# A change to a kernel

A Trainium2 kernel in raw Bass. Each change is traced through the code before it is run; then its result is given, and at the end why.

## The inputs

From the reference program:

~~~python
kernel_name = 'mk_adaln_d1_jaxref_r4_d2d41f'
~~~

The reference program's inputs, by name, type and shape:

~~~text
L0_attn_X: float32 [4, 512, 512]
L0_attn_W_in: float32 [512, 1536]
L0_attn_b_in: float32 [1536]
L0_attn_W_out: float32 [512, 512]
L0_attn_b_out: float32 [512]
L0_attn_gamma: float32 [512]
L0_attn_beta: float32 [512]
L0_ffn_W_up: float32 [512, 512]
L0_ffn_W_down: float32 [512, 512]
L0_ffn_W_gate: float32 [8, 512]
L0_ffn_W_expert: float32 [512, 512]
L0_c: float32 [4, 512]
L0_wmod: float32 [512, 3072]
~~~

## The kernel

This version passes the check below. Parts that the changes do not touch are left out, as marked.

~~~python
import concourse.bass as bass
from concourse import mybir
from contextlib import ExitStack
P = 128
B, S, D = 4, 512, 512
NT = S // P
NC = D // P
ROT = D // 4
NE = 8
NCOMP = 6
EPS = 1e-5
MIN_GATE = 0.25
IDENTITY_WEIGHT = 0.5
COL_GAMMA, COL_BETA, COL_BQ, COL_C, COL_WG = 0, NC, 2 * NC, 3 * NC, 3 * NC + NC * B
# ... lines 15 to 22 left out
MOD_BANK, MODT_BANK = 4, 5
D_BANKS = (4, 5)
T_BANKS = (6, 7)
SUM_BANK = 6
SMALL_BANK = 7
def build(nc, X, cols, ident, rot, w, wmod, brow, out):
# ... lines 29 to 34 left out
    x_batch = X.rearrange("b (t p) d -> b p t d", p=P)
    out_batch = out.rearrange("b (t p) d -> b p t d", p=P)
    ROW_CA, ROW_SA, ROW_GA, ROW_GB = range(4)
    mod_rows = nc.dram_tensor("mod_rows", (4, B, D), f32, kind="Internal").ap()
    ctx = ExitStack()
    with ctx:
        def sb(name, shape, dt=f32):
            return ctx.enter_context(nc.sbuf_tensor(name, shape, dt))
        def sem(name):
            return ctx.enter_context(nc.semaphore(name))
# ... lines 45 to 47 left out
        stage = sb("stage", [P, 2, NC * D])
# ... lines 49 to 52 left out
        xs = sb("xs", [P, B * NT * D])
# ... lines 54 to 57 left out
        gate_bc = sb("gate_bc", [P, B * D])
        bkv_bc = sb("bkv_bc", [P, 2, D])
        bo_bc = sb("bo_bc", [P, D])
        rot_sb = sb("rot_sb", [P, NT, 2 * ROT])
        v_sb = sb("v_sb", [P, 2, D])
        es = v_sb
# ... lines 64 to 83 stand in the diff
        xmv = sb("xmv", [P, NT, 2])
        xve = sb("xve", [P, NT])
        xrs = sb("xrs", [P, NT])
# ... lines 87 to 98 left out
        lgt = prod[0:2 * NE, 0:S]
        lg2 = sb("lg2", [P, NT, 2 * NE])
        sc_t = lg2[:, 0:3, :]
# ... lines 102 to 107 left out
        trw = sb("trw", [P, NT, 2])
        rsum = sb("rsum", [P, NT])
        ps = ctx.enter_context(nc.psum_tensor("ps", [P, 8, 512], f32))
        col_in = sem("col_in")
        const_in = sem("const_in")
        x_in = sem("x_in")
        x0_in = [sem(f"x0_in{i}") for i in range(2)]
        wm_in = [sem(f"wm_in{i}") for i in range(NCOMP)]
        ca_w = [sem(f"ca_w{k}") for k in range(NC)]
        sa_w = [sem(f"sa_w{k}") for k in range(NC)]
        wkv_in = [[sem(f"wkv_in{k}{i}") for i in range(2)] for k in range(NC)]
        w_in = [sem(f"w_in{i}") for i in range(7)]
        row_out = sem("row_out")
        ca_in = sem("ca_in")
        ga_in = sem("ga_in")
        gb_in = [sem(f"gb_in{b}") for b in range(B)]
        cst = sem("cst")
        c_exp = sem("c_exp")
        c_steps = sem("c_steps")
        wg_hi_s = sem("wg_hi_s")
        mod_ps = sem("mod_ps")
        mod_sb = sem("mod_sb")
        mod_row_s = sem("mod_row_s")
# ... lines 131 to 134 left out
        whi = sem("whi")
        wlo = sem("wlo")
        wlo_q = sem("wlo_q")
# ... lines 138 to 141 left out
        abs_s = sem("abs_s")
        gate_out = sem("gate_out")
# ... lines 144 to 149 stand in the diff
        xn_s = sem("xn_s")
        scaled0_s = sem("scaled0_s")
# ... lines 152 to 181 left out
        def x_slot(b):
            return xs[:, b * NT * D:(b + 1) * NT * D]
# ... lines 184 to 187 left out
        def before_on_pair(b, t):
            n = b * NT + t
            while n > 0:
                n -= 1
                if kv_pair(n // NT, n % NT) == kv_pair(b, t):
                    return n
            return None
        N_CONST = 3 * 16
# ... lines 196 to 203 stand in the diff
            for k in range(NC):
                sp.dma_start(x_slot(2)[:, k * D:(k + 1) * D], wmod[1][:, k * D:(k + 1) * D]).then_inc(ca_w[k], 16)
            for i in range(2):
                sp.dma_start(x_slot(0)[:, 2 * i * D:2 * (i + 1) * D].rearrange("p (t d) -> p t d", t=2),
                             x_batch[0][:, 2 * i:2 * i + 2, :]).then_inc(x0_in[i], 16)
            for k in range(NC):
                sp.dma_start(x_slot(3)[:, k * D:(k + 1) * D], wmod[0][:, k * D:(k + 1) * D]).then_inc(sa_w[k], 16)
            sp.dma_start(idn[:], ident).then_inc(ident_in, 16)
# ... lines 212 to 220 stand in the diff
                if b > 1:
                    sp.wait_ge(x_in, (b - 1) * 16)
                sp.dma_start(x_slot(b).rearrange("p (t d) -> p t d", t=NT), x_batch[b]).then_inc(x_in, 16)
            def load_modulation(b):
                sp.wait_ge(h1_s, b * NT)
                sp.dma_start(ca_bc[:], mod_rows[ROW_CA, b:b + 1, :].to_broadcast([P, D])).then_inc(ca_in, 16)
                sp.dma_start(sa_bc[:], mod_rows[ROW_SA, b:b + 1, :].to_broadcast([P, D])).then_inc(ca_in, 16)
            def load_gate_b(b):
                sp.wait_ge(x2_dve, b * 2 + 2)
# ... lines 230 to 248 stand in the diff
            sp.dma_start(mod_rows[ROW_GB], gate_rows[32:32 + B, :]).then_inc(gate_out, 16)
            sp.wait_ge(gate_out, 32)
            for b in range(B):
# ... lines 252 to 260 stand in the diff
            load_modulation(2)
            load_modulation(3)
# ... lines 263 to 265 left out
            sp.dma_start(w_raw[6], w[6]).then_inc(w_in[6], 16)
            load_gate_b(B - 1)
            for i in range((B - 1) * NT):
                sp.wait_ge(out_s, i + 1)
                sp.dma_start(out_rows[i], xs[:, i * D:(i + 1) * D]).then_inc(out_dma, 16)
            for i, (t, part, _) in enumerate(LAST_PARTS):
                sp.wait_ge(last_out, i + 1)
                sp.dma_start(out_rows[(B - 1) * NT + t][:, part], xs[:, tok(B - 1, t)][:, part]).then_inc(out_dma, 16)
            sp.wait_ge(out_dma, ((B - 1) * NT + len(LAST_PARTS)) * 16)
        @block.gpsimd
        def _(pool):
            def power(dst, src, n, s):
                nc.gpsimd.tensor_tensor(dst, src, expo[:, 0:n], ALU.pow).then_inc(s, 1)
# ... lines 279 to 283 left out
            def rstd_h(g, t0, n):
                pool.wait_ge(hve_s, g * NT + t0 + n)
                wait(pool, z_s, g * NT)
                nc.gpsimd.tensor_tensor(hrs[:, t0:t0 + n], hve[:, t0:t0 + n], expo[:, 0:n], ALU.pow).then_inc(hrs_s, n)
            def low_chunk(i, k, s):
                nc.gpsimd.tensor_tensor(w_lo[:, W_ORDER[i], k, :], w_raw[i][:, k * D:(k + 1) * D],
                                        w_hi[:, W_ORDER[i], k, :].bitcast(f32), ALU.subtract).then_inc(s, 1)
            def low_part(i, hi_ready, counts, s):
                for k in range(NC):
                    pool.wait_ge(hi_ready, counts[k])
                    low_chunk(i, k, s)
# ... lines 295 to 300 stand in the diff
                wait(pool, wgt_s, n - 1)
                power(rnm[:, t % 2, :], nsq[:, t % 2, :], 2, rnm_s)
                pool.wait_ge(rnm_s, n + 1)
                wait(pool, kacc, n - 1)
                nc.gpsimd.tensor_tensor(wgt[:, t % 2:t % 2 + 1], rnm[:, t % 2, 0:1], rnm[:, t % 2, 1:2],
                                        ALU.mult).then_inc(wgt_s, 1)
            def x2_out(b, t):
                pool.wait_ge(o_y, b * NT + t + 1)
                h = h_row_of(b, t)
                nc.gpsimd.tensor_tensor(h, h, gate_bc[:, b * D:(b + 1) * D], ALU.mult).then_inc(og_pool, 1)
                pool.wait_ge(og_pool, b * 2 + t - 1)
                nc.gpsimd.tensor_tensor(xs[:, tok(b, t)], xs[:, tok(b, t)], h, ALU.add).then_inc(x2_pool, 1)
            def base(g, t):
                pool.wait_ge(z_s, g * NT + t + 1)
                h = h_row_of(g, t)
                nc.gpsimd.tensor_tensor(h, h, bo_bc[:], ALU.add).then_inc(base_s, 1)
            def scale_rows(g, t):
                pool.wait_ge(xn_s, (g - 1) * NT + t + 1)
                if g >= 2:
                    pool.wait_ge(x2_dve if t < 2 else x2_pool, (g - 2) * 2 + t % 2 + 1)
                if t == 0:
                    pool.wait_ge(ca_in, g * 32)
                nc.gpsimd.tensor_tensor(h_row_of(g, t), z[:, t, :], ca_bc[:], ALU.mult).then_inc(scaled_s, 1)
            def attention(b):
                if b == 0:
# ... lines 326 to 339 stand in the diff
                    if b < B - 1:
                        scale_rows(b + 1, 0)
                        scale_rows(b + 1, 1)
                    if b == 1:
                        pool.wait_ge(ga_in, B * 16)
                    x2_out(b - 1, 2)
                    x2_out(b - 1, 3)
                    if b < B - 1:
                        scale_rows(b + 1, 2)
                        scale_rows(b + 1, 3)
# ... lines 350 to 352 left out
                    rstd_h(b + 1, 0, NT)
                    weight(b, 2)
                    weight(b, 3)
                pool.wait_ge(afold, b * 3 + 3)
                if b == 0:
                    pool.wait_ge(const_in, N_CONST)
                    pool.wait_ge(wlo_out, NC)
                    for t in range(NT):
                        base(0, t)
                if b < B - 1:
                    for t in range(NT):
# ... lines 364 to 382 stand in the diff
            x2_out(B - 1, 2)
            x2_out(B - 1, 3)
            low_part(6, whi, (5,) * NC, wlo_down)
            for g in range(B + 2, 2 * B):
                rstd_h(g, 0, NT)
        @block.scalar
        def _(act):
            def split_hi(i):
                act.wait_ge(w_in[i], 16)
                if i in (4, 5):
                    act.wait_ge(kv_ps, B * NT)
                if i == 6:
                    act.wait_ge(q_ps, B * NC)
                nc.scalar.activation(w_hi[:, W_ORDER[i]].rearrange("p k n -> p (k n)"), w_raw[i], ACT.Copy).then_inc(whi, 1)
            def norm_sums(b, t):
                n = b * NT + t
                wait(act, rnm_s, n - 1)
                k_rows, v_rows = ps[:, kv_pair(b, t)[0], :], v_sb[:, t % 2, :]
                for i, (src, ready) in enumerate(((k_rows, kb_s), (v_rows, kv_sb))):
# ... lines 402 to 405 left out
            def split_hi_kv(i, k):
                act.wait_ge(wkv_in[k][i], 16)
                nc.scalar.activation(w_hi[:, W_ORDER[i], k, :], w_raw[i][:, k * D:(k + 1) * D],
                                     ACT.Copy).then_inc(whi_v if i else whi_k, 1)
            def t0_evac(t):
                act.wait_ge(t_ps, t + 1)
                bank = ps[:, T_BANKS[t % 2], :]
                for c in range(NC):
                    part = bank[:, c * P:(c + 1) * P]
                    nc.scalar.activation(part, part, ACT.Identity, bias=col[:, COL_BETA + c:COL_BETA + c + 1],
                                         scale=col[:, COL_GAMMA + c:COL_GAMMA + c + 1]).then_inc(t0_full, 1)
# ... lines 417 to 419 left out
            def x_sums(g):
                act.wait_ge(x_in, g * 16)
                for t in range(NT):
                    wait(act, xsum_s, (g - 2) * 2 * NT + t)
                    nc.scalar.activation(xjunk[:], xs[:, tok(g, t)], ACT.Identity,
                                         accum_out=xsum[:, t:t + 1]).then_inc(xsum_s, 1)
            def x_squares(g):
                act.wait_ge(xmn_s, g - 1)
                for t in range(NT):
                    act.wait_ge(xsum_s, (g - 2) * 2 * NT + NT + t)
                    nc.scalar.activation(xjunk[:], xs[:, tok(g, t)], ACT.Square, bias=xmn[:, t:t + 1],
                                         accum_out=xss[:, t:t + 1]).then_inc(xsum_s, 1)
            def normalise_x(g):
                wait(act, t_ps, g * NC)
                act.wait_ge(xnm_s, g)
                for t in range(NT):
                    nc.scalar.activation(z[:, t, :], xs[:, tok(g, t)], ACT.Identity, bias=xnm[:, t:t + 1],
                                         scale=xrs[:, t:t + 1]).then_inc(xn_s, 1)
            def normalise(g, t0, n):
# ... lines 439 to 441 left out
                for t in range(t0, t0 + n):
                    src = h_row_of(g, t) if g < B else xs[:, tok(g - B, t)]
                    nc.scalar.activation(z[:, t, :], src, ACT.Identity, bias=hnm[:, t:t + 1],
                                         scale=hrs[:, t:t + 1]).then_inc(z_s, 1)
            def t_evac(g, c):
# ... lines 447 to 449 left out
                if g >= B:
                    j = (g - B) * NC + c
                    scale, bias = cb_col[:, j:j + 1], sb_col[:, j:j + 1]
                else:
                    scale, bias = col[:, COL_GAMMA + c:COL_GAMMA + c + 1], col[:, COL_BETA + c:COL_BETA + c + 1]
                nc.scalar.activation(whole, whole, ACT.Identity, bias=bias, scale=scale).then_inc(t_full, 1)
                act.wait_ge(t_full, n + 1 - NC)
                nc.scalar.activation(t_hi[:, g % 2, c, :], whole, ACT.Copy).then_inc(t_his, 1)
            def q_evac(b, c):
# ... lines 459 to 463 left out
                nc.scalar.activation(whole, whole, ACT.Identity,
                                     bias=ab_col[:, c:c + 1], scale=a_col[:, c:c + 1]).then_inc(q_full, 1)
                act.wait_ge(q_full, n + 1)
                nc.scalar.activation(g_hi[:, c, :], whole, ACT.Copy).then_inc(q_his, 1)
# ... lines 468 to 470 left out
            def e_evac(b, t):
# ... lines 472 to 475 left out
                    act.wait_ge(eg_s, 2 * (t - 2) + 2)
                else:
# ... lines 478 to 509 stand in the diff
                norm_sums(b, 3)
                if b == B - 1:
                    split_hi(5)
                for c in range(NC):
                    t_evac(b + 1, c)
                if b + 2 < B:
                    normalise_x(b + 2)
            act.wait_ge(col_in, 16)
# ... lines 518 to 540 stand in the diff
                act.wait_ge(lg_ps, b + 1)
                nc.scalar.activation(lgt, ps[0:2 * NE, SMALL_BANK, :], ACT.Copy).then_inc(lg_t, 1)
# ... lines 543 to 547 left out
                if not last:
                    normalise(b + B + 1, 0, NT)
                for c in range(NC):
                    if not last:
                        t_evac(b + B + 1, c)
                    if c % 2 or last:
                        e_evac(b, c // 2 if not last else c)
                if not last:
                    e_evac(b, 2)
                    e_evac(b, 3)
            split_hi(4)
# ... lines 559 to 564 left out
        def _(dve):
# ... lines 566 to 571 left out
            def split_lo_out(k):
                dve.wait_ge(whi, 2)
                v.tensor_tensor(w_lo[:, WO, k, :], w_raw[3][:, k * D:(k + 1) * D],
                                w_hi[:, WO, k, :].bitcast(f32), ALU.subtract).then_inc(wlo_out, 1)
            def x_stats(g):
                dve.wait_ge(x_in, g * 16)
                for t in range(NT):
                    v.bn_stats(xst[:, t, :], xs[:, tok(g, t)]).then_inc(xst_s, 1)
            def x_aggr(g):
                for t in range(NT):
                    dve.wait_ge(xst_s, g * NT + t + 1)
                    v.bn_aggr(xmv[:, t, :], xst[:, t, :]).then_inc(xmv_s, 1)
                dve.wait_ge(xmv_s, g * NT + NT)
                v.tensor_scalar(xve[:], xmv[:, :, 1], EPS, None, ALU.add).then_inc(xve_s, 1)
            def x_mean(g):
                dve.wait_ge(xsum_s, (g - 2) * 2 * NT + NT)
                v.tensor_scalar(xmn[:], xsum[:], -1.0 / D, None, ALU.mult).then_inc(xmn_s, 1)
            def x_var(g):
                dve.wait_ge(xsum_s, (g - 1) * 2 * NT)
                v.tensor_scalar(xve[:], xss[:], 1.0 / D, EPS, ALU.mult, ALU.add).then_inc(xve_s, 1)
# ... lines 592 to 599 left out
            def h_row(g, t):
                n = g * NT + t
                h = h_row_of(g, t)
                dve.wait_ge(scaled_s, n + 1 - NT)
                if t == 0:
                    dve.wait_ge(ca_in, g * 32)
                v.tensor_tensor(h, h, sa_bc[:], ALU.add).then_inc(h1_s, 1)
            def h_stats(g, t):
                dve.wait_ge(h1_s, g * NT + t + 1)
                v.bn_stats(hst[:, t, :], h_row_of(g, t)).then_inc(hst_s, 1)
# ... lines 610 to 614 left out
            def h_aggr(g, t0, n):
                for t in range(t0, t0 + n):
                    dve.wait_ge(hst_s, g * NT + t + 1)
                    v.bn_aggr(hmv[:, t, :], hst[:, t, :]).then_inc(hmv_s, 1)
                dve.wait_ge(hmv_s, g * NT + t0 + n)
                v.tensor_scalar(hve[:, t0:t0 + n], hmv[:, t0:t0 + n, 1], EPS, None, ALU.add).then_inc(hve_s, n)
            def h_shift(g, t0, n):
                dve.wait_ge(hrs_s, g * NT + t0 + n)
                v.scalar_tensor_tensor(hnm[:, t0:t0 + n], hmv[:, t0:t0 + n, 0], -1.0, hrs[:, t0:t0 + n],
                                       ALU.mult, ALU.mult).then_inc(hnm_s, n)
            def t0_split(t):
                dve.wait_ge(t_his, t + 1)
                at = slice(t * P, (t + 1) * P)
                v.tensor_tensor(t_lo[:, 0, :, at], ps[:, T_BANKS[t % 2], :].rearrange("p (c s) -> p c s", c=NC),
                                t_hi[:, 0, :, at].bitcast(f32), ALU.subtract).then_inc(t_los, 1)
            def t_split(g, c):
                dve.wait_ge(t_his, g * NC + c + 1)
                v.tensor_tensor(t_lo[:, g % 2, c, :], ps[:, T_BANKS[c % 2], :], t_hi[:, g % 2, c, :].bitcast(f32),
                                ALU.subtract).then_inc(t_los, 1)
            def kv_rows(b, t):
                n = b * NT + t
                k_bank, v_bank = kv_pair(b, t)
                dve.wait_ge(kv_ps, n + 1)
                v.tensor_tensor(ps[:, k_bank, :], ps[:, k_bank, :], bkv_bc[:, 0, :], ALU.add).then_inc(kb_s, 1)
                wait(dve, nsq_s, (n - 1) * 2)
                v.tensor_tensor(v_sb[:, t % 2, :], ps[:, v_bank, :], bkv_bc[:, 1, :], ALU.add).then_inc(kv_sb, 1)
# ... lines 641 to 668 left out
            def a_pairs(b):
# ... lines 670 to 675 left out
            def a_evac(b):
                dve.wait_ge(a_ps, b + 1)
                v.tensor_scalar(a_col[:], ps[:, SUM_BANK, 0:NC], 1.0 - IDENTITY_WEIGHT, IDENTITY_WEIGHT,
                                ALU.mult, ALU.add).then_inc(a_sb, 1)
                dve.wait_ge(a_sb, b + 1)
                v.tensor_tensor(ab_col[:], a_col[:], col[:, COL_BQ:COL_BQ + NC], ALU.mult).then_inc(ab_sb, 1)
            def q_split(b, c):
                dve.wait_ge(q_his, b * NC + c + 1)
                v.tensor_tensor(g_lo[:, c, :], ps[:, Q_BANKS[c], :], g_hi[:, c, :].bitcast(f32),
                                ALU.subtract).then_inc(q_los, 1)
            def o_evac(b, t):
# ... lines 687 to 690 left out
                v.tensor_tensor(h, ps[:, O_BANKS[t], :], h, ALU.add).then_inc(o_y, 1)
            def x2_out(b, t):
                dve.wait_ge(o_y, b * NT + t + 1)
                h = h_row_of(b, t)
                v.tensor_tensor(h, h, gate_bc[:, b * D:(b + 1) * D], ALU.mult).then_inc(og_dve, 1)
                dve.wait_ge(og_dve, b * 2 + t + 1)
                v.tensor_tensor(xs[:, tok(b, t)], xs[:, tok(b, t)], h, ALU.add).then_inc(x2_dve, 1)
            def finish_rows(b):
                o_evac(b, 0)
                o_evac(b, 1)
                x2_out(b, 0)
# ... lines 702 to 741 stand in the diff
                    h_row(b + 1, 3)
# ... lines 743 to 774 stand in the diff
                kv_products(b, 3)
                t_split(b + 1, 0)
# ... lines 777 to 812 stand in the diff
            def h_row0(t):
                if t == 0:
                    dve.wait_ge(xrs_s, 1)
                    dve.wait_ge(bc_ps, 2)
# ... lines 817 to 823 stand in the diff
                v.tensor_tensor(w_lo[:, W_ORDER[i], k, :], w_raw[i][:, k * D:(k + 1) * D],
                                w_hi[:, W_ORDER[i], k, :].bitcast(f32), ALU.subtract).then_inc(wlo_v if i else wlo_k, 1)
            def mod_gates():
                dve.wait_ge(mod_row_s, 1)
                v.tensor_scalar(mod_sign, ps[:, MOD_BANK, :], 0.0, 0.5, ALU.is_ge, ALU.subtract).then_inc(sign_s, 1)
                dve.wait_ge(sign_s, 1)
                v.scalar_tensor_tensor(gate_rows, mod_abs, 2 * MIN_GATE, mod_sign, ALU.max, ALU.mult).then_inc(gate_s, 1)
            def mod_cols():
                dve.wait_ge(modt_ps, 1)
                turned = ps[:, MODT_BANK, :].rearrange("p (c j b) -> p j b c", c=NC, j=4)
                v.tensor_scalar(cb_col[:].rearrange("p (b c) -> p b c", c=NC), turned[:, 2, 0:B, :], 1.0, None,
# ... lines 835 to 859 stand in the diff
                dve.wait_ge(lg_s, b * 2 + 1)
                v.tensor_tensor(lg[:], lg2[:, :, 0:NE], lg2[:, :, NE:2 * NE], ALU.add).then_inc(lg_s, 1)
# ... lines 862 to 865 left out
                v.tensor_tensor(tdif[:], top8[:, :, 0:2], top8[:, :, 0:1].to_broadcast([P, NT, 2]),
                                ALU.subtract).then_inc(top_s, 1)
            def routing_sum(b):
                dve.wait_ge(ex_s, b + 1)
                v.tensor_tensor(tsum[:], tex[:, :, 0], tex[:, :, 1], ALU.add).then_inc(lg_sum, 1)
# ... lines 871 to 873 left out
                v.tensor_tensor(trw[:], tex[:], trec[:].rearrange("p (t o) -> p t o", o=1).to_broadcast([P, NT, 2]),
                                ALU.mult).then_inc(lg_sum, 1)
                dve.wait_ge(lg_sum, b * 3 + 3)
                v.tensor_tensor(rsum[:], trw[:, :, 0], trw[:, :, 1], ALU.add).then_inc(rsum_s, 1)
# ... lines 878 to 888 left out
            def d_evac_last(i):
                t, part, bank = LAST_PARTS[i]
# ... lines 891 to 905 left out
            def ffn(b):
                last = b == B - 1
# ... lines 908 to 932 left out
            a_evac(B - 1)
            for c in range(NC):
                q_split(B - 1, c)
# ... lines 936 to 938 left out
            h_aggr(B + 1, 0, NT)
            finish_rows(B - 1)
            h_shift(B + 1, 0, NT)
# ... lines 942 to 944 left out
        def _(pe):
            mm = nc.tensor.matmul
            def three(dst, l_hi, l_lo, r_hi, r_lo, start, stop):
# ... lines 948 to 962 stand in the diff
                                  MODS[j][1][:, k * D:(k + 1) * D], start=(k == 0), stop=(k == NC - 1),
                                  tile_position=(0, 32 * j))
                last.then_inc(mod_ps, 1)
            def mod_turn():
                pe.wait_ge(mod_row_s, 1)
                for c in range(NC):
                    last = nc.tensor.transpose(ps[:, MODT_BANK, c * P:(c + 1) * P], mod_raw[:, c * P:(c + 1) * P], idn[:])
                last.then_inc(modt_ps, 1)
            def transposes0(t):
                pe.wait_ge(z_s, t + 1)
                wait(pe, t_los, t - 1)
                for c in range(NC):
                    last = nc.tensor.transpose(ps[:, T_BANKS[t % 2], c * P:(c + 1) * P], z[:, t, c * P:(c + 1) * P], idn[:])
                last.then_inc(t_ps, 1)
            def transposes(g, c):
# ... lines 978 to 980 left out
                for t in range(NT):
                    last = nc.tensor.transpose(ps[:, T_BANKS[c % 2], t * P:(t + 1) * P], z[:, t, c * P:(c + 1) * P], idn[:])
                last.then_inc(t_ps, 1)
            def kv_tile(b, t):
# ... lines 985 to 987 left out
                    pe.wait_ge(kprod, prior + 1)
                if b > 0 and t == 2:
# ... lines 990 to 995 stand in the diff
                        pe.wait_ge(t_los, b * NC + k + 1)
                    lo, hi = t_lo[:, b % 2, k, t * P:(t + 1) * P], t_hi[:, b % 2, k, t * P:(t + 1) * P]
                    for bank, r, split in zip(banks, (WK, WV), (wlo_k, wlo_v)):
                        if t == 0:
                            pe.wait_ge(split, k + 1)
                        last = three(ps[:, bank, :], hi, lo, w_hi[:, r, k, :], w_lo[:, r, k, :], k == 0, k == NC - 1)
                last.then_inc(kv_ps, 1)
            def feature_chunk(g, bank, r, c, s):
                for k in range(NC):
                    last = three(ps[:, bank, :], w_hi[:, r, k, c * P:(c + 1) * P], w_lo[:, r, k, c * P:(c + 1) * P],
                                 t_hi[:, g % 2, k, :], t_lo[:, g % 2, k, :], k == 0, k == NC - 1)
                last.then_inc(s, 1)
            def a_sums(b):
# ... lines 1009 to 1011 left out
                mm(a[:, 0:1], pair[:, 0, :], half[:, 1:2], start=True, stop=True)
                mm(a[:, 1:2], pair[:, 1, :], half[:, 1:2], start=True, stop=True)
                mm(a[:, 2:3], acc[:, 2 * P:3 * P], half[:, 0:1], start=True, stop=True)
                mm(a[:, 3:4], acc[:, 3 * P:4 * P], half[:, 0:1], start=True, stop=True).then_inc(a_ps, 1)
# ... lines 1016 to 1024 left out
            def attention(b):
# ... lines 1026 to 1039 left out
                for c in range(NC):
                    if b == 0 and c == 0:
                        pe.wait_ge(wlo_q, NC)
# ... lines 1043 to 1073 stand in the diff
                for k in range(NC):
                    if b == 0 and t == 0:
                        pe.wait_ge(wlo_expert, k + 1)
# ... lines 1077 to 1079 left out
            def ffn(b):
                last = b == B - 1
                pe.wait_ge(t_los, (b + B) * NC + NC)
                for k in range(NC):
                    mm(ps[0:2 * NE, SMALL_BANK, :], wg_r[:, k, :], t_hi[:, b % 2, k, :], start=(k == 0), stop=False)
                    done = mm(ps[0:NE, SMALL_BANK, :], wg_r[:, k, 0:NE], t_lo[:, b % 2, k, :], start=False, stop=(k == NC - 1))
# ... lines 1086 to 1138 left out
    w_in = a["L0_attn_W_in"].reshape(D, 3, D)[:, :, perm]
# ... lines 1140 to 1142 left out
    wmod = a["L0_wmod"].reshape(D, NCOMP, D)
# ... lines 1144 to 1170 left out
~~~

## The check

Each version is built for the chip and then run in the instruction-level simulator with its race detector on. The run must end, and the outputs must be finite and agree with the reference within bounds. A version can fail by a data race, a semaphore race, a deadlock, NaN or inf, wrong values, a read of memory that it has not written, or a refusal by the build. The simulator fills memory that was never written with NaN and refuses most reads of bytes that still belong to an earlier tile.

## Change 1, to the kernel above

~~~diff
--- before.py
+++ after.py
@@ -64,20 +64,21 @@
         prod = sb("prod", [P, D + 2 * ROT])
         cross = sb("cross", [P, 2 * ROT])
         acc = sb("acc", [P, D + 2 * ROT])
-        rows = v_sb[0:B]
-        mod_raw, mod_abs, mod_sign, gate_rows = (xs[:, ((B - 1) * NT + i) * D:((B - 1) * NT + i + 1) * D] for i in range(4))
+        sc0 = prod[:, 0:D].rearrange("p (k m) -> p k m", k=NC)
+        rows = v_sb[0:64, 0, :]
+        mod_raw, mod_abs, mod_sign, gate_rows = (stage[:, 1, i * D:(i + 1) * D] for i in range(4))
         col = sb("col", [P, COLS])
         idn = sb("idn", [P, P])
         half = sb("half", [P, 2])
         xnm = sb("xnm", [P, NT])
         fold = cross[:].rearrange("p (i r) -> p i r", i=2)
         pair = sb("pair", [P, 2, ROT])
-        ones = pair[0:1, 0, :]
         expo = sb("expo", [P, NT])
         sc = sb("sc", [P, NC * B + 32 - B])
         cb_col = sb("cb_col", [P, B * NC])
         sb_col = sb("sb_col", [P, B * NC])
         xsum = sb("xsum", [P, NT])
+        row_bias = xsum[0:64, 0:1]
         xmn = sb("xmn", [P, NT])
         xss = sb("xss", [P, NT])
         xst = sb("xst", [P, NT, 6])
@@ -144,6 +145,7 @@
         lg_t = sem("lg_t")
         lg_ps2 = sem("lg_ps2")
         bc_ps = sem("bc_ps")
+        ca1_s = sem("ca1_s")
         afold = sem("afold")
         xst_s, xmv_s, xve_s, xrs_s = (sem(n) for n in ("xst_s", "xmv_s", "xve_s", "xrs_s"))
         xnm_s = sem("xnm_s")
@@ -196,8 +198,8 @@
         HALF = D // 2
         LAST_PARTS = [(0, slice(0, D), 4), (1, slice(0, D), 5), (2, slice(0, D), 6), (3, slice(0, HALF), 7), (3, slice(HALF, D), 4)]
         W_ORDER = (WK, WV, WQ, WO, WUP, WEXP, WDOWN)
-        MODS = ((2, x_slot(3)), (5, gate_bc[:]), (4, stage[:, 0, :]), (3, stage[:, 1, :]))
-        w_raw = (stage[:, 0, :], stage[:, 1, :], x_slot(2), stage[:, 0, :], stage[:, 1, :], stage[:, 0, :], stage[:, 1, :])
+        MODS = ((2, x_slot(2)), (5, gate_bc[:]), (4, stage[:, 0, :]), (3, stage[:, 1, :]))
+        w_raw = (stage[:, 0, :], stage[:, 1, :], x_slot(3), stage[:, 0, :], stage[:, 1, :], stage[:, 0, :], stage[:, 1, :])
         @block.sync
         def _(sp):
             sp.dma_start(col[:], cols).then_inc(col_in, 16)
@@ -212,9 +214,7 @@
             for k in range(NC):
                 for i in range(2):
                     sp.dma_start(w_raw[i][:, k * D:(k + 1) * D], w[i][:, k * D:(k + 1) * D]).then_inc(wkv_in[k][i], 16)
-            sp.wait_ge(mod_sb, 2)
-            sp.dma_start(mod_rows[ROW_CA], rows[:, 0, :]).then_inc(row_out, 16)
-            sp.dma_start(mod_rows[ROW_SA], rows[:, 1, :]).then_inc(row_out, 16)
+            sp.dma_start(x_slot(1).rearrange("p (t d) -> p t d", t=NT), x_batch[1]).then_inc(x_in, 16)
             sp.dma_start(bkv_bc[:].rearrange("p a d -> p (a d)"), brow[0:1, 0:2 * D].to_broadcast([P, 2 * D])).then_inc(const_in, 16)
             sp.dma_start(rot_sb[:], rot).then_inc(const_in, 16)
             def load_x(b):
@@ -230,19 +230,21 @@
                 sp.wait_ge(x2_pool, b * 2 + 2)
                 sp.dma_start(gate_bc[:, b * D:(b + 1) * D],
                              mod_rows[ROW_GB, b:b + 1, :].to_broadcast([P, D])).then_inc(gb_in[b], 16)
-            load_x(1)
-            sp.wait_ge(mod_ps, 2)
+            sp.dma_start(MODS[1][1], wmod[MODS[1][0]]).then_inc(wm_in[MODS[1][0]], 16)
+            sp.wait_ge(mod_sb, 1)
+            sp.dma_start(mod_rows[ROW_CA], rows[0:B, :]).then_inc(row_out, 16)
+            sp.dma_start(mod_rows[ROW_SA], rows[32:32 + B, :]).then_inc(row_out, 16)
             sp.dma_start(MODS[0][1], wmod[MODS[0][0]]).then_inc(wm_in[MODS[0][0]], 16)
             sp.wait_ge(row_out, 32)
             load_modulation(1)
-            sp.dma_start(MODS[1][1], wmod[MODS[1][0]]).then_inc(wm_in[MODS[1][0]], 16)
-            sp.dma_start(w_raw[2], w[2]).then_inc(w_in[2], 16)
             sp.wait_ge(wlo_k, NC)
             sp.dma_start(MODS[2][1], wmod[MODS[2][0]]).then_inc(wm_in[MODS[2][0]], 16)
             sp.wait_ge(wlo_v, NC)
             sp.dma_start(MODS[3][1], wmod[MODS[3][0]]).then_inc(wm_in[MODS[3][0]], 16)
+            sp.dma_start(w_raw[2], w[2]).then_inc(w_in[2], 16)
             sp.dma_start(bo_bc[:], brow[0:1, 2 * D:3 * D].to_broadcast([P, D])).then_inc(const_in, 16)
-            sp.wait_ge(mod_ps, 3)
+            sp.wait_ge(mod_ps, 2)
+            load_x(2)
             sp.dma_start(w_raw[3], w[3]).then_inc(w_in[3], 16)
             sp.wait_ge(gate_s, 1)
             sp.dma_start(mod_rows[ROW_GA], gate_rows[0:B, :]).then_inc(gate_out, 16)
@@ -252,9 +254,8 @@
                 sp.dma_start(gate_bc[:, b * D:(b + 1) * D],
                              mod_rows[ROW_GA, b:b + 1, :].to_broadcast([P, D])).then_inc(ga_in, 16)
             sp.wait_ge(wlo_q, NC)
-            load_x(2)
+            load_x(3)
             sp.wait_ge(modt_ps, 1)
-            load_x(3)
             sp.dma_start(w_raw[4], w[4]).then_inc(w_in[4], 16)
             sp.wait_ge(wlo_out, NC)
             sp.dma_start(w_raw[5], w[5]).then_inc(w_in[5], 16)
@@ -295,6 +296,9 @@
             def low_kv(i, k):
                 pool.wait_ge(whi_v if i else whi_k, k + 1)
                 low_chunk(i, k, wlo_v if i else wlo_k)
+            def low_q(k):
+                pool.wait_ge(whi, 1)
+                low_chunk(2, k, wlo_q)
             def weight(b, t):
                 n = b * NT + t
                 pool.wait_ge(nsq_s, n * 2 + 2)
@@ -326,14 +330,16 @@
                     rstd_x(1)
                 weight(b, 0)
                 if b == 0:
-                    scale_rows(1, 0)
-                    scale_rows(1, 1)
-                    scale_rows(1, 2)
+                    for t in range(NT):
+                        scale_rows(1, t)
+                    rstd_h(1, 0, 2)
+                    low_q(0)
+                    low_q(1)
                     weight(b, 1)
-                    scale_rows(1, 3)
-                    rstd_h(1, 0, 2)
+                    rstd_h(1, 2, 2)
+                    low_q(2)
+                    low_q(3)
                     weight(b, 2)
-                    rstd_h(1, 2, 2)
                     weight(b, 3)
                     rstd_x(2)
                 else:
@@ -364,19 +370,18 @@
                         base(b + 1, t)
                 else:
                     low_part(5, whi, (3,) * NC, wlo_expert)
-            pool.wait_ge(cst, 4)
+            pool.wait_ge(cst, 3)
             rstd_x(0)
             low_kv(0, 0)
+            rstd_h(0, 0, 1)
             low_kv(1, 0)
-            rstd_h(0, 0, 1)
+            rstd_h(0, 1, 1)
             low_kv(0, 1)
-            rstd_h(0, 1, 1)
+            rstd_h(0, 2, 1)
             low_kv(1, 1)
-            rstd_h(0, 2, 1)
+            rstd_h(0, 3, 1)
             low_kv(0, 2)
-            rstd_h(0, 3, 1)
             low_kv(1, 2)
-            low_part(2, whi, (1,) * NC, wlo_q)
             for b in range(B):
                 attention(b)
             rstd_h(B + 1, 0, NT)
@@ -478,32 +483,41 @@
                     wait(act, d_y, (b * NT + t - 2) * 2 + 1)
                 nc.scalar.activation(es[:, t % 2, :], ps[:, E_BANKS[t], :], ACT.Copy,
                                      scale=rsum[:, t:t + 1]).then_inc(es_s, 1)
+            def first_attention():
+                norm_sums(0, 0)
+                normalise_x(1)
+                t0_evac(2)
+                t0_evac(3)
+                split_hi(2)
+                norm_sums(0, 1)
+                normalise(1, 0, 2)
+                act.wait_ge(mod_ps, 2)
+                nc.scalar.activation(mod_abs, ps[:, MOD_BANK, :], ACT.Abs, scale=2.0).then_inc(abs_s, 1)
+                act.wait_ge(abs_s, 1)
+                nc.scalar.activation(mod_raw, ps[:, MOD_BANK, :], ACT.Copy).then_inc(mod_row_s, 1)
+                normalise(1, 2, 2)
+                x_sums(2)
+                norm_sums(0, 2)
+                split_hi(3)
+                t_evac(1, 0)
+                norm_sums(0, 3)
+                t_evac(1, 1)
+                x_squares(2)
+                t_evac(1, 2)
+                t_evac(1, 3)
+                normalise_x(2)
             def attention(b):
-                if b > 0:
-                    for c in range(NC):
-                        q_evac(b - 1, c)
+                for c in range(NC):
+                    q_evac(b - 1, c)
                 norm_sums(b, 0)
-                if b == 0:
-                    normalise_x(1)
-                elif b + 2 < B:
+                if b + 2 < B:
                     x_sums(b + 2)
                     x_squares(b + 2)
                 norm_sums(b, 1)
-                if b == 0:
-                    act.wait_ge(mod_ps, 3)
-                    nc.scalar.activation(mod_abs, ps[:, MOD_BANK, :], ACT.Abs, scale=2.0).then_inc(abs_s, 1)
-                    act.wait_ge(abs_s, 1)
-                    nc.scalar.activation(mod_raw, ps[:, MOD_BANK, :], ACT.Copy).then_inc(mod_row_s, 1)
-                    split_hi(3)
-                    x_sums(2)
-                    x_squares(2)
-                elif b < B - 1:
+                if b < B - 1:
                     normalise(b + 1, 0, 2)
                 norm_sums(b, 2)
-                if b == 0:
-                    normalise(1, 0, 2)
-                    normalise(1, 2, 2)
-                elif b < B - 1:
+                if b < B - 1:
                     normalise(b + 1, 2, 2)
                 else:
                     normalise(B, 0, NT)
@@ -518,23 +532,26 @@
             nc.scalar.activation(sc_t[:, 0, :], col[:, COL_C:COL_C + NC * B], ACT.Exp, scale=-1.0).then_inc(c_exp, 1)
             nc.scalar.activation(wg_r[:, :, 0:NE], col[:, COL_WG:COLS].rearrange("p (k e) -> p k e", k=NC),
                                  ACT.Copy).then_inc(wg_hi_s, 1)
-            act.wait_ge(mod_ps, 2)
-            nc.scalar.activation(rows[:, 1, :], ps[0:B, 1, :], ACT.Copy).then_inc(mod_sb, 1)
-            for k in range(3):
+            act.wait_ge(cst, 5)
+            act.wait_ge(bc_ps, 1)
+            nc.scalar.activation(ps[:, 2, :], ps[:, 2, :], ACT.Identity, bias=half[:, 0:1], scale=half[:, 0:1]).then_inc(ca1_s, 1)
+            for k in range(2):
                 split_hi_kv(0, k)
                 split_hi_kv(1, k)
+            split_hi_kv(0, 2)
             normalise(0, 0, 1)
+            act.wait_ge(mod_ps, 1)
+            nc.scalar.activation(rows, ps[0:64, MOD_BANK, :], ACT.Identity, bias=row_bias, scale=half[0:64, 0:1]).then_inc(mod_sb, 1)
+            split_hi_kv(1, 2)
+            split_hi_kv(0, 3)
             t0_evac(0)
             normalise(0, 1, 1)
-            split_hi_kv(0, 3)
             split_hi_kv(1, 3)
             normalise(0, 2, 1)
             t0_evac(1)
             normalise(0, 3, 1)
-            split_hi(2)
-            t0_evac(2)
-            t0_evac(3)
-            for b in range(B):
+            first_attention()
+            for b in range(1, B):
                 attention(b)
             def ffn(b):
                 last = b == B - 1
@@ -702,40 +719,73 @@
                 o_evac(b, 2)
                 x2_out(b, 1)
                 o_evac(b, 3)
+            def first_attention():
+                x_stats(1)
+                t0_split(1)
+                x_aggr(1)
+                dve.wait_ge(const_in, 32)
+                dve.wait_ge(row_out, 32)
+                x_shift(1)
+                kv_rows(0, 0)
+                kv_products(0, 0)
+                kv_sum(0, 0)
+                h_row(1, 0)
+                h_row(1, 1)
+                h_stats(1, 0)
+                h_stats(1, 1)
+                h_aggr(1, 0, 2)
+                t0_split(2)
+                kv_rows(0, 1)
+                h_row(1, 2)
+                h_row(1, 3)
+                h_shift(1, 0, 2)
+                t0_split(3)
+                h_stats(1, 2)
+                h_stats(1, 3)
+                h_aggr(1, 2, 2)
+                kv_products(0, 1)
+                h_shift(1, 2, 2)
+                kv_sum(0, 1)
+                mod_gates()
+                kv_rows(0, 2)
+                kv_products(0, 2)
+                mod_cols()
+                kv_sum(0, 2)
+                x_mean(2)
+                kv_rows(0, 3)
+                t_split(1, 0)
+                kv_products(0, 3)
+                t_split(1, 1)
+                kv_sum(0, 3)
+                a_pairs(0)
+                x_var(2)
+                t_split(1, 2)
+                t_split(1, 3)
+                x_shift(2)
+                for k in range(NC):
+                    split_lo_out(k)
             def attention(b):
-                if b > 0:
-                    a_evac(b - 1)
-                    for c in range(NC):
-                        q_split(b - 1, c)
-                if b == 0:
-                    x_stats(1)
-                    x_aggr(1)
-                    dve.wait_ge(const_in, 32)
-                    dve.wait_ge(row_out, 32)
+                a_evac(b - 1)
+                for c in range(NC):
+                    q_split(b - 1, c)
                 kv_rows(b, 0)
-                if b == 0:
-                    x_shift(1)
-                    t0_split(2)
                 kv_products(b, 0)
-                if b == 0:
-                    t0_split(3)
-                if b > 0:
-                    finish_rows(b - 1)
-                    if b + 2 < B:
-                        x_mean(b + 2)
+                finish_rows(b - 1)
+                if b + 2 < B:
+                    x_mean(b + 2)
                 kv_sum(b, 0)
-                if 0 < b < B - 1:
+                if b < B - 1:
                     h_row(b + 1, 0)
                     h_row(b + 1, 1)
-                elif b == B - 1:
+                else:
                     for t in range(NT):
                         x2_rows(B, t)
                     h_aggr(B, 0, NT)
                 kv_rows(b, 1)
-                if b > 0 and b + 2 < B:
+                if b + 2 < B:
                     x_var(b + 2)
                 kv_products(b, 1)
-                if 0 < b < B - 1:
+                if b < B - 1:
                     h_stats(b + 1, 0)
                     h_stats(b + 1, 1)
                     h_row(b + 1, 2)
@@ -743,32 +793,14 @@
                     h_stats(b + 1, 2)
                     h_stats(b + 1, 3)
                     h_aggr(b + 1, 0, NT)
-                elif b == 0:
-                    mod_gates()
-                    h_row(1, 0)
-                    h_row(1, 1)
-                    h_stats(1, 0)
-                    h_stats(1, 1)
-                    h_aggr(1, 0, 2)
-                    x_mean(2)
                 else:
                     h_shift(B, 0, NT)
                 kv_sum(b, 1)
-                if 0 < b < B - 1:
+                if b < B - 1:
                     h_shift(b + 1, 0, NT)
                 kv_rows(b, 2)
-                if b == 0:
-                    h_shift(1, 0, 2)
-                    h_row(1, 2)
-                    h_row(1, 3)
-                    h_stats(1, 2)
-                    h_stats(1, 3)
-                    h_aggr(1, 2, 2)
                 kv_products(b, 2)
-                if b == 0:
-                    h_shift(1, 2, 2)
-                    mod_cols()
-                if b + 2 < B and b > 0:
+                if b + 2 < B:
                     x_shift(b + 2)
                 kv_sum(b, 2)
                 kv_rows(b, 3)
@@ -777,36 +809,32 @@
                 t_split(b + 1, 1)
                 kv_sum(b, 3)
                 a_pairs(b)
-                if b == 0:
-                    x_var(2)
                 t_split(b + 1, 2)
                 t_split(b + 1, 3)
-                if b == 0:
-                    x_shift(2)
-                    for k in range(NC):
-                        split_lo_out(k)
             v.memset(half[:, 0:1], 1.0).then_inc(cst, 1)
             v.memset(half[:, 1:2], 0.5).then_inc(cst, 1)
-            v.memset(ones, 1.0).then_inc(cst, 1)
             v.memset(expo[:], -0.5).then_inc(cst, 1)
+            v.memset(xsum[0:32, 0:1], 1.0).then_inc(cst, 1)
+            v.memset(xsum[32:64, 0:1], 0.0).then_inc(cst, 1)
             v.memset(sc[:, NC * B:], 0.0).then_inc(cst, 1)
             dve.wait_ge(c_exp, 1)
             v.tensor_scalar(sc_t[:, 1, :], sc_t[:, 0, :], 1.0, None, ALU.add).then_inc(c_steps, 1)
             dve.wait_ge(c_steps, 1)
             v.reciprocal(sc_t[:, 2, :], sc_t[:, 1, :]).then_inc(c_steps, 1)
             dve.wait_ge(c_steps, 2)
+            first = col[:, COL_C:COL_C + NC * B].rearrange("p (k b) -> p k b", k=NC)[:, :, 0:1]
+            v.tensor_tensor(sc0, sc_t[:, 2, :].rearrange("p (k b) -> p k b", k=NC)[:, :, 0:1].to_broadcast([P, NC, P]),
+                            first.to_broadcast([P, NC, P]), ALU.mult).then_inc(c_steps, 1)
             v.tensor_tensor(sc[:, 0:NC * B], sc_t[:, 2, :], col[:, COL_C:COL_C + NC * B], ALU.mult).then_inc(c_steps, 1)
             dve.wait_ge(wg_hi_s, 1)
             v.tensor_tensor(wg_r[:, :, NE:2 * NE], col[:, COL_WG:COLS].rearrange("p (k e) -> p k e", k=NC),
                             wg_r[:, :, 0:NE].bitcast(f32), ALU.subtract).then_inc(c_steps, 1)
-            dve.wait_ge(mod_ps, 1)
-            v.tensor_scalar(rows[:, 0, :], ps[0:B, 0, :], 1.0, None, ALU.add).then_inc(mod_sb, 1)
             for t in range(NT):
                 if t % 2 == 0:
                     dve.wait_ge(x0_in[t // 2], 16)
                 v.bn_stats(xst[:, t, :], xs[:, tok(0, t)]).then_inc(xst_s, 1)
             x_aggr(0)
-            dve.wait_ge(bc_ps, 1)
+            dve.wait_ge(ca1_s, 1)
             for t in range(NT):
                 v.scalar_tensor_tensor(h_row_of(0, t), xs[:, tok(0, t)], xmv[:, t, 0:1], ps[:, 2, :],
                                        ALU.subtract, ALU.mult).then_inc(scaled0_s, 1)
@@ -817,7 +845,6 @@
                 dve.wait_ge(scaled0_s, t + 1)
                 h = h_row_of(0, t)
                 v.scalar_tensor_tensor(h, h, xrs[:, t:t + 1], ps[:, 3, :], ALU.mult, ALU.add).then_inc(h1_s, 1)
-                h_stats(0, t)
             def split_lo_kv(i, k):
                 dve.wait_ge(whi_v if i else whi_k, k + 1)
                 dve.wait_ge(wlo_v if i else wlo_k, k)
@@ -835,25 +862,21 @@
                                 ALU.add).then_inc(col_sb, 1)
                 v.tensor_copy(sb_col[:].rearrange("p (b c) -> p b c", c=NC), turned[:, 3, 0:B, :]).then_inc(col_sb, 1)
             h_row0(0)
+            h_stats(0, 0)
             h_aggr(0, 0, 1)
-            h_row0(1)
-            h_aggr(0, 1, 1)
-            h_shift(0, 0, 1)
-            h_row0(2)
-            h_aggr(0, 2, 1)
-            h_shift(0, 1, 1)
-            h_row0(3)
-            h_aggr(0, 3, 1)
-            h_shift(0, 2, 1)
+            for t in range(1, NT):
+                h_row0(t)
+                h_shift(0, t - 1, 1)
+                h_stats(0, t)
+                h_aggr(0, t, 1)
             t0_split(0)
             h_shift(0, 3, 1)
             split_lo_kv(0, 3)
             split_lo_kv(1, 3)
-            t0_split(1)
-            for b in range(B):
+            first_attention()
+            dve.wait_ge(ga_in, B * 16)
+            for b in range(1, B):
                 attention(b)
-                if b == 0:
-                    dve.wait_ge(ga_in, B * 16)
             def routing(b):
                 dve.wait_ge(lg_ps2, b + 1)
                 v.tensor_copy(lg2[:], ps[:, SMALL_BANK, 0:NT * 2 * NE].rearrange("p (t e) -> p t e", t=NT)).then_inc(lg_s, 1)
@@ -948,15 +971,22 @@
                 mm(dst, l_hi, r_hi, start=start, stop=False)
                 mm(dst, l_hi, r_lo, start=False, stop=False)
                 return mm(dst, l_lo, r_hi, start=False, stop=stop)
-            def mod_row(bank, src, sems):
+            def mod_first(bank, src, sems):
                 for k in range(NC):
-                    pe.wait_ge(sems[k % len(sems)], 16)
-                    last = mm(ps[0:B, bank, :], sc[:, k * B:(k + 1) * B], src[:, k * D:(k + 1) * D],
-                              start=(k == 0), stop=(k == NC - 1))
+                    pe.wait_ge(sems[k], 16)
+                    last = mm(ps[:, bank, :], sc0[:, k, :], src[:, k * D:(k + 1) * D], start=(k == 0), stop=(k == NC - 1))
+                last.then_inc(bc_ps, 1)
+            def mod_pair():
+                for k in range(NC):
+                    for j, src in enumerate((x_slot(2), x_slot(3))):
+                        last = mm(ps[32 * j:32 * j + 32, MOD_BANK, :], sc[:, k * B:k * B + 32],
+                                  src[:, k * D:(k + 1) * D], start=(k == 0), stop=(k == NC - 1),
+                                  tile_position=(0, 32 * j))
                 last.then_inc(mod_ps, 1)
             def mod_rest():
-                for _, s in zip(range(4), MODS):
-                    pe.wait_ge(wm_in[s[0]], 16)
+                for comp, _ in MODS:
+                    pe.wait_ge(wm_in[comp], 16)
+                pe.wait_ge(mod_sb, 1)
                 for k in range(NC):
                     for j in range(4):
                         last = mm(ps[32 * j:32 * j + 32, MOD_BANK, :], sc[:, k * B:k * B + 32],
@@ -990,6 +1020,8 @@
                     pe.wait_ge(o_y, (b - 1) * NT + NT)
                 banks = kv_pair(b, t)
                 for k in range(NC):
+                    if b == 0 and t == 0 and k == 2:
+                        transposes0(1)
                     if b == 0 and k == 0:
                         pe.wait_ge(t_los, t + 1)
                     if b > 0 and t == 0:
@@ -1043,31 +1075,28 @@
                         pe.wait_ge(sign_s, 1)
                     if b == 0 and c == 1:
                         pe.wait_ge(col_sb, 2)
+                    if b == 0 and c == 0:
+                        transposes(1, 0)
+                        transposes(1, 1)
                     if c < 2:
                         wait(pe, o_y, (b - 1) * NT + c + 1)
                     else:
                         pe.wait_ge(kv_sb, b * NT + 3)
                         pe.wait_ge(kprod, b * NT + 3)
                     feature_chunk(b, Q_BANKS[c], WQ, c, q_ps)
-                    if c == 1:
+                    if c == 1 and b > 0:
                         transposes(b + 1, 0)
                         transposes(b + 1, 1)
-                    if c == 2:
+                    if c == (2 if b > 0 else 1):
                         transposes(b + 1, 2)
                         transposes(b + 1, 3)
                 a_sums(b)
-            pe.wait_ge(c_steps, 3)
-            mod_row(0, x_slot(2), ca_w)
-            def broadcast0(i):
-                pe.wait_ge(mod_sb, i + 1)
-                mm(ps[:, 2 + i, :], ones, rows[0:1, i, :], start=True, stop=True).then_inc(bc_ps, 1)
-            broadcast0(0)
-            mod_row(1, x_slot(3), sa_w)
-            broadcast0(1)
+            pe.wait_ge(c_steps, 4)
+            mod_first(2, x_slot(2), ca_w)
+            mod_first(3, x_slot(3), sa_w)
+            mod_pair()
             pe.wait_ge(ident_in, 16)
             transposes0(0)
-            transposes0(1)
-            pe.wait_ge(mod_sb, 2)
             for b in range(B):
                 attention(b)
             def expert_rows(b, t):
~~~

### Trace

1. The diff, hunk by hunk.
- Views: `sc0` on `prod[:, 0:D]`; `rows` = `v_sb[0:64, 0, :]`; `mod_raw..gate_rows` move from x slot 3 to `stage[:, 1]`; `ones` goes; `row_bias` = `xsum[0:64, 0:1]`.
- New semaphore `ca1_s`. `MODS[0]` now uses `x_slot(2)`, and `w_raw[2]` uses `x_slot(3)`.
- SP: x batch 1 loads early; row stores wait `mod_sb` 1; loads are reordered; `mod_ps` target 3 becomes 2.
- Pool: `low_q` split between weights; `cst` 4 becomes 3; `rstd_h(0, ...)` reordered.
- ACT: bank 2 gets +1 in place, `rows` is written from bank 4, and `first_attention` replaces the b==0 branches.
- DVE: new memsets, `sc0`, `first_attention`, reordered `h_row0` loop.
- PE: `mod_first` into banks 2 and 3, `mod_pair` into bank 4; `transposes0(1)` moves inside `kv_tile(0,0)`; `transposes(1, c)` move earlier in the Q loop.

2. Are the DVE counters renumbered consistently? `cst` runs half0=1, half1=2, expo=3, xsum ones=4, xsum zeros=5, sc padding=6. Pool needs `expo`, so 3 is right. ACT needs `half` and `row_bias`, so 5 is right. `c_steps` runs add=1, reciprocal=2, sc0=3, sc=4, wg_r=5. PE waits 4, which covers both `sc0` and `sc`; the padding memset is earlier on the same in-order DVE queue. These counts agree.

3. Shapes and values. `sc_t[:, 2, :]` has 16 columns, viewed as [P,4,4], sliced to [P,4,1] and broadcast to [P,4,128]. That gives 512 columns, the size of `sc0`. `mod_first` uses `sc0[:, k, :]` as 128 stationary columns, so every row of bank 2 holds the batch-0 product with `wmod[1]`, and bank 3 that with `wmod[0]`. ACT adds `half[:, 0:1]` = 1 to bank 2, the old `rows + 1`. In `mod_pair` the last slice is 12:44, exactly the width 16+28. Quadrant 0 takes slot 2 (`wmod[1]`) and quadrant 1 takes slot 3 (`wmod[0]`). `row_bias` is 1 on partitions 0-31 and 0 on 32-63, so `rows[0:B]` is scale+1 and `rows[32:32+B]` the shift. Both match the stores.

4. Do the interleaved groups in bank 4 destroy each other? The Trainium skill's PSUM page says `first_mm` clears bits per bank and written quadrant. Here j=0 writes partitions 0-31 and j=1 writes 32-63, so the groups are independent.

5. Can PE overwrite banks still being read? ACT reads bank 4 after `mod_ps` 1, and `mod_rest` now waits `mod_sb` 1. DVE reads bank 2 after `ca1_s` and bank 3 after `bc_ps` 2. The first K/V tile waits `t_los` 1, from `t0_split(0)`, after all four `h_row0` on DVE. It also follows `t0_evac(0)`, which is after the `rows` activation on ACT. The removed `mod_sb` 2 guard protected banks 0 and 1, which no modulation row uses any more.

6. Is `sc0` or `rows` overwritten early? DVE passes `bc_ps` 2 in `h_row0(0)` before `kv_products(0,0)` can reuse `prod`, and both `mod_first` calls are then done. DVE waits `row_out` 32 before `kv_rows(0,0)` writes `v_sb[:, 0, :]`. Both close.

7. The x slots. SP refills slot 2 (`MODS[0]`) and slot 3 (`w[2]`) only after `mod_sb` 1, which follows `mod_ps` 1, so `mod_pair` has read both. `load_x(2)` comes after `mod_ps` 2, when `mod_rest` has read slot 2. `load_x(3)` comes after `wlo_q` 4; each `low_q` waits `whi` 1, so hi and lo reads of slot 3 are over. `x_in` goes 16, 32, 48, and `load_x` waits the earlier total before issuing. A shared semaphore between flights is therefore harmless.

8. `stage`. `MODS[2]` and `MODS[3]` wait `wlo_k` 4 and `wlo_v` 4. ACT writes `mod_abs` and `mod_raw` to `stage[:, 1]` after `mod_ps` 2; the four 512-column slices fill 2048. `w[4]` enters that half after `gate_out` 32 and `modt_ps` 1, after the gate DMA and the transposes. `w[3]` enters half 0 after `mod_ps` 2.

9. Does the start-up order deadlock? ACT does `split_hi_kv(0,0)` and `(1,0)` before `normalise(0,0,1)`, so pool passes `low_kv(0,0)` to `rstd_h(0,0,1)`. DVE's `h_shift(0,0)` follows `h_row0(1)`. The middle trip `h_shift(0,1)` needs `rstd_h(0,1,1)` after `low_kv(1,0)`; `h_shift(0,3)` needs `low_kv(1,1)`, whose hi chunk is already queued. `t0_evac(1)` needs `t_ps` 2, now inside `kv_tile(0,0)` before its k=2 waits. PE reaches it with `t_los` 1 and `wlo_k`, `wlo_v` at 2, none of which needs ACT past that point. `z_s` 2 comes from `normalise(0,1,1)`, before `t0_evac(1)`. This part runs.

10. ACT now does `normalise_x(1)` before `t0_evac(2)`, and it waits `t_ps` 4. Is that circular? `transposes0(2)` waits `t_los` 1 and `transposes0(3)` waits `t_los` 2. DVE does `t0_split(1)` before `kv_rows(0,0)`, and `z_s` 4 precedes on ACT. Neither transpose needs `t0_evac(2)`. Their issue place on PE is left out; a place after `kv_tile(0,2)` would block, one after tiles 0 and 1 would not. No printed line shows a cycle.

11. The rest of `first_attention`. Pool: weight 0, four `scale_rows` after `xn_s` and `ca_in` 32, `rstd_h(1,0,2)` after `hve_s` 6, which DVE supplies before any wait on weight 1. `low_q(0)` needs `split_hi(2)`, whose DMA waits only `wlo_v` and earlier items. Weight 1 needs `norm_sums(0,1)`, after `kv_rows(0,1)`. `h_shift(1,2,2)` needs `rstd_h(1,2,2)`, right after weight 1. `mod_gates` needs ACT past `normalise(1,0,2)` and `mod_ps` 2; K/V tiles 2 and 3 have `t_los` 3 and 4 and `kprod` 2 by then. `x_mean(2)` needs `xsum_s` 4, issued before `norm_sums(0,2)`.

12. The end of batch 0. PE passes `wlo_q` 4 without needing transposes of batch 1, then issues `transposes(1,0)` and `(1,1)`. `t_split(1,0)` is after `kv_rows(0,3)`, `t_evac(1,0)` after `norm_sums(0,2)`. `transposes(1,2)` and `(1,3)` follow Q chunk 1, which needs `col_sb` 2, supplied earlier on DVE. `x_squares(2)` needs `xmn_s` 1, already issued; `x_var(2)` then reaches `xsum_s` 8, and pool gives `rstd_x(2)` after weight 3. The chain drains.

13. `xsum` column 0 is reused by `x_sums(2)` as accumulator after its wait for `x_in` 32, whose load SP issues after `mod_sb` 1, the increment of the activation that read `row_bias`, and the memsets are behind `cst` 5. The definition of `xjunk` is left out.

14. No fault follows from the printed lines. The riskiest accesses are `normalise_x(1)` before the last two first-batch evacuations, closed by `transposes0` needing only `t_los` `t - 1`, and the reuse of `v_sb` as `rows`, closed by `dve.wait_ge(row_out, 32)`. The forecast is a pass, with left-out PE placement as the remaining doubt.

Verdict before the run: it passes the check (chance of passing: 80 in 100).

### Result

The version failed with a semaphore race.

~~~text
SemaphoreRace: DVE (I-1113) waits for semaphore $101 const_in >= 32, which can be met by SP (I-73) (incremented it to 16), SP (I-74) (incremented it to 32) and also by SP (I-74) (incremented it to 32), SP (I-89) (incremented it to 48): on hardware the wait may pass after either.
~~~

## Trying a fix

DVE wants `const_in` 32, the total of the `bkv_bc` load (I-73, to 16) and the `rot_sb` load (I-74, to 32). The `bo_bc` load (I-89, to 48) raises the same semaphore. SP issues it after `wlo_v` 4, which DVE itself supplies in `split_lo_kv(1, 3)`, before its wait. So I-89 is ordered after neither that wait nor the two counted loads, and parts of its count may stand in for parts of I-74's. The change moved batch 1's x load from behind the two loads to before them; DVE's earlier `x_in` wait in `x_stats(1)` likely used to cover their increments. A repair can order I-89 after both. An SP wait for 32 before `bo_bc` does so and keeps the early x load. The printed later `x_in` loads already have such waits.

~~~diff
--- before.py
+++ after.py
@@ -243,4 +243,5 @@
             sp.dma_start(MODS[3][1], wmod[MODS[3][0]]).then_inc(wm_in[MODS[3][0]], 16)
             sp.dma_start(w_raw[2], w[2]).then_inc(w_in[2], 16)
+            sp.wait_ge(const_in, 32)
             sp.dma_start(bo_bc[:], brow[0:1, 2 * D:3 * D].to_broadcast([P, D])).then_inc(const_in, 16)
             sp.wait_ge(mod_ps, 2)
~~~

The third increment is now issued only after both counted loads have landed, so 32 has one meaning for DVE, and Pool's final target of 48 stays. The two loads are issued earlier on SP and depend on no engine, so the new wait cannot close a cycle. The remaining risk is another fault hidden behind this one, in left-out PE placement or in a reused buffer such as `stage`, `v_sb` or an x slot. Chance of passing: 72 in 100.

The patched version passed the check.

The run confirms that the added SP wait removes the reported race and that no other fault was hidden behind it; the patched version was not run on a chip. The patch cures the fault and keeps the change whole. It gives up one overlap: SP holds `bo_bc` and every later load until the first two loads have landed. That the earlier `x_in` wait used to cover them was not tested alone.

## Why change 1 failed

The rule that decides is the one for a wait for at least a count of DMA increments: an increment that it does not count is safe only when it is ordered after the wait, or after the increments that the wait counts, unless the waiting engine already knows that those have landed. The Trainium skill's DMA page gives the reason: a DMA's engines finish one by one, so of two DMAs in flight on one semaphore the later can fill the earlier one's count. A chip could therefore let `kv_rows(0, 0)` read a stale `bkv_bc`, or later work a stale `rot_sb` (not run).

Before the change batch 1's x load stood behind both loads on SP. By the same page an increment lands only after every earlier write of its engine, so a full `x_in` count, waited for in `x_stats(1)`, likely proved that both had landed. In front of them it proves nothing.

The trace in hindsight. No step visited `const_in`. Step 11 traced `first_attention` but skipped `dve.wait_ge(const_in, 32)`, and step 8 followed the `stage` loads past the `bo_bc` line behind them. Step 7 asked the right question, but only of `x_in`, where `load_x` waits for the earlier total. Listing the three `.then_inc(const_in, 16)` lines against the two targets, 32 and `N_CONST = 3 * 16`, would have shown that the first target lies below the final total with nothing that orders the third load's increment after DVE's wait or after the other two loads' increments. Step 1 noted "x batch 1 loads early" without asking what its old place behind the two constant loads had ordered. Step 14's "No fault follows from the printed lines" was therefore false, since the increments and both waits are printed, and its remaining doubt, the left-out PE placement, pointed elsewhere. The patched version passed the whole check with the lines behind the deadlock, bank and value steps unchanged.

To carry over. When a change reorders DMA loads, list every increment of each shared semaphore and check each wait below the final total: the later DMA's increment must be ordered after that wait, or after the earlier DMAs' full count, unless the waiting engine already knows that the earlier DMAs have landed. An unchanged wait line needs this check too, since a moved load may have been what ordered it.
